# A change to a kernel

A Trainium2 kernel in raw Bass. Each change is traced through the code before it is run; then its result is given, and at the end why.

## The inputs

From the reference program:

~~~python
kernel_name = 'mk_flamingo_gated_d1_seqx_r4_1c551d'
~~~

The reference program's inputs, by name, type and shape:

~~~text
x: float32 [32, 128, 256]
ctx_768: float32 [32, 128, 192]
g_xattn: float32 [1]
g_ffn: float32 [1]
L0_xattn_Wq: float32 [256, 1024]
L0_xattn_Wk: float32 [192, 1024]
L0_xattn_Wv: float32 [192, 1024]
L0_xattn_Wo: float32 [1024, 256]
L0_xattn_bo: float32 [256]
L0_ffn_gate_w: float32 [8, 256]
L0_ffn_fc1_w: float32 [8, 1024, 256]
L0_ffn_fc1_b: float32 [8, 1, 1024]
L0_ffn_fc2_w: float32 [8, 1024, 256]
L0_ffn_fc2_b: float32 [8, 1, 256]
~~~

## The kernel

This version passes the check below. Parts that the changes do not touch are left out, as marked.

~~~python
import concourse.bass as bass
from concourse import mybir
from contextlib import ExitStack
P = 128
B, S, D, DE = 32, 128, 256, 192
HEADS, DH = 16, 64
INNER = HEADS * DH
E, H = 8, 1024
N = B * S
CAP = 2 * ((N + E - 1) // E)
EPS = 1e-5
SCALE = 1.0 / 8.0
GB = 4
NG = B // GB
TOK = GB * S
NP = HEADS // 2
DK = D // P
HALF = INNER // 2
R2 = DE - P
HK = H // P
# ... lines 21 to 27 stand in the diff
    eng.sem_inc(sem, 1)
class Route:
    def __init__(self, sb, tag, nb, u32):
# ... lines 31 to 33 left out
        self.mask, self.before = sb(f"mask{tag}", [P, 2, nb + 1, E]), sb(f"before{tag}", [P, 2, nb + 1, E])
# ... lines 35 to 37 left out
class Steps:
    def __init__(self, eng, sem):
        self.eng, self.sem, self.base, self.n = eng, sem, 0, 0
    def mark(self, ins):
        ins.then_inc(self.sem, 1)
        self.n += 1
        return self.n
    def after(self, n=None):
        self.eng.wait_ge(self.sem, self.base + (self.n if n is None else n))
# ... lines 47 to 65 stand in the diff
    with ExitStack() as keep:
        def sem(name):
            return keep.enter_context(nc.semaphore(name))
        fixed = keep.enter_context(nc.sbuf_tensor("fixed", [P, W + 2], f32))
        blank, tanh_g = fixed[:, 0:W], fixed[:, W:W + 2]
        taken = keep.enter_context(nc.sbuf_tensor("taken", [P, 2, 2, E], f32))
        ident = keep.enter_context(nc.sbuf_tensor("ident", [P, P], f32))
        first = keep.enter_context(nc.sbuf_tensor("first", [P, E, EH], f32))
        keep.enter_context(nc.sbuf_tensor("round_up", [P, ROUND_UP], f32))
        w1_raw = keep.enter_context(nc.sbuf_tensor("w1_raw", [P, DK, H], f32))
        w2_raw = keep.enter_context(nc.sbuf_tensor("w2_raw", [P, HK, D], f32))
        w1_split = [keep.enter_context(nc.sbuf_tensor(f"w1_split{n}", [P, DK, H], mybir.dt.float32r)) for n in range(2)]
        w2_split = [keep.enter_context(nc.sbuf_tensor(f"w2_split{n}", [P, HK, D], mybir.dt.float32r)) for n in range(2)]
        s_e0_lo = sem("e0_lo")
# ... lines 80 to 86 stand in the diff
    for _ in range(count):
        nc.tensor.matmul(bank[:, 0:rhs.shape[-1]], lhsT, rhs, start=True, stop=True)
def load_first_layer(sp, fc1T, e, w1_raw, done_sem):
    sp.dma_start(w1_raw[:, :, :], fc1T[bass.ds(e, 1), :, :].rearrange("o (k p) h -> p (o k) h", p=P)).then_inc(done_sem, 16)
def load_second_layer(sp, fc2, e, w2_raw, done_sem):
    sp.dma_start(w2_raw[:, :, :], fc2[bass.ds(e, 1), :, :].rearrange("o (k p) d -> p (o k) d", p=P)).then_inc(done_sem, 16)
# ... lines 93 to 105 stand in the diff
    wv_e = sb("wv_e", [P, INNER], f32r)
    v_sb = sb("v_sb", [P, 2, GB, HALF])
    xT_h, xT_l = sb("xT_h", [P, DK, TOK], f32r), sb("xT_l", [P, DK, TOK], f32r)
    c_h, c_l, c_d, c_t = ([sb(f"{n}{par}", [P, TOK], f32r) for par in range(2)] for n in ("c_h", "c_l", "c_d", "c_t"))
    c_raw = sb("c_raw", [P, 2, TOK])
    work = sb("work", [P, 2 * 1024])
    probs = [work[:, 0:1024].rearrange("p (s k) -> p s k", s=8), sb("probs_odd", [P, 2 * GB, P])]
# ... lines 113 to 117 left out
    pT = sb("pT", [P, 2, TOK])
    sb("line_up", [P, LINE_UP])
    aT_h, aT_l = sb("aT_h", [P, NP, TOK], f32r), sb("aT_l", [P, NP, TOK], f32r)
    packed = sb("packed", [P, GB, W])
# ... lines 122 to 130 left out
    shift1, shift2 = sb("shift1", [P, GB]), sb("shift2", [P, GB])
    minus_mean = sb("minus_mean", [P, GB])
# ... lines 133 to 136 left out
    route = Route(sb, "", GB, u32)
# ... lines 138 to 142 left out
    def ps(name):
        return ctx.enter_context(nc.psum_tensor(name, [P, TOK], f32))
    key_bank, value_bank, query_bank, out_bank = ps("key_bank"), ps("value_bank"), ps("query_bank"), ps("out_bank")
    score = [ps("score0"), ps("score1")]
    probT = [ps("probT0"), ps("probT1")]
    (
        s_consts, s_wo_in, s_c_in, s_x_in, s_xr_in, s_small_in, s_w_hi,
        s_w_lo, s_tanh, s_bias_o, s_blank, s_q_ready, s_k_ready, s_v_ready, s_s_ready, s_pt_ready,
        s_av_ready, s_o_ready, s_xt_ready, s_lg_ready, s_pr_ready, s_packed, s_f_ready, s_at_hi,
        s_f_hi, s_q_done, s_k_done, s_v_done, s_pt_done0, s_pt_done1, s_at_split, s_f_split, s_negmax,
        s_exp, s_p_ready, s_o_done, s_xa_done, s_xb_done, s_lg_done, s_pr_done, s_first_done, s_stats1,
# ... lines 154 to 160 stand in the diff
        "av_ready", "o_ready", "xt_ready", "lg_ready", "pr_ready", "packed", "f_ready", "at_hi",
        "f_hi", "q_done", "k_done", "v_done", "pt_done0", "pt_done1", "at_split", "f_split", "negmax",
        "exp", "p_ready", "o_done", "xa_done", "xb_done", "lg_done", "pr_done", "first_done", "stats1",
# ... lines 164 to 177 stand in the diff
        return misc_done(kinds[0], (u - 1) // NP) if kinds else (s_q_done, u)
    def last_bank(b):
        return (query_bank, value_bank, score[0], score[1])[b]
    def attended_bank(w):
        return key_bank if w == STEPS - 1 else out_bank
    @block.sync
    def _(sp):
        def load_x(g, dst, done_sem):
            sp.dma_start(rows[:, dst], x_v[:, bass.ds(g * GB, GB), :]).then_inc(done_sem, 16)
        def load_ctx(g):
            cols = bass.ds(g * TOK, TOK)
            sp.dma_start(c_raw[:, 0, :], ctxT[0:P, cols]).then_inc(s_c_in, 16)
            sp.dma_start(c_raw[0:R2, 1, :], ctxT[P:DE, cols]).then_inc(s_c_in, 16)
            sp.dma_start(c_raw[R2:P, 1, :], ctxT[P:DE, cols]).then_inc(s_c_in, 16)
# ... lines 192 to 198 left out
        for half in range(2):
            cols = slice(half * HALF, (half + 1) * HALF)
            load_kv(wv, wv_raw[half], half, s_wv_in[half])
            if half == 0:
                sp.dma_start(w1_raw[:, :, 0:P], wq[:, 0:P].rearrange("(k p) n -> p k n", p=P)).then_inc(s_pair_in, 16)
                sp.dma_start(wk_raw[0][:, 0:P], wk[0:P, 0:P]).then_inc(s_pair_in, 16)
                sp.dma_start(wk_raw[0][0:R2, HALF:HALF + P], wk[P:DE, 0:P]).then_inc(s_pair_in, 16)
                sp.dma_start(wk_raw[0][R2:P, HALF:HALF + P], wk[P:DE, 0:P]).then_inc(s_pair_in, 16)
                pair_cols = slice(P, HALF)
                sp.dma_start(w1_raw[:, :, pair_cols], wq[:, pair_cols].rearrange("(k p) n -> p k n", p=P)).then_inc(s_wq_in[0], 16)
                sp.dma_start(wk_raw[0][:, P:HALF], wk[0:P, pair_cols]).then_inc(s_wk_in[0], 16)
                sp.dma_start(wk_raw[0][0:R2, HALF + P:INNER], wk[P:DE, pair_cols]).then_inc(s_wk_in[0], 16)
                sp.dma_start(wk_raw[0][R2:P, HALF + P:INNER], wk[P:DE, pair_cols]).then_inc(s_wk_in[0], 16)
            else:
                sp.dma_start(w1_raw[:, :, cols], wq[:, cols].rearrange("(k p) n -> p k n", p=P)).then_inc(s_wq_in[1], 16)
                load_kv(wk, wk_raw[1], 1, s_wk_in[1])
        for k, (src, n) in enumerate(((g_x, 0), (g_f, 1))):
            sp.dma_start(tanh_g[:, n:n + 1], src.rearrange("(o n) -> o n", o=1).to_broadcast([P, 1])).then_inc(s_small_in, 16)
# ... lines 217 to 252 stand in the diff
        sp.wait_ge(s_x_in, 16 * NG)
        sp.wait_ge(s_c_in, 48 * NG)
    @block.gpsimd
    def _(pool):
# ... lines 257 to 278 left out
        nc.gpsimd.memset(blank[:, D + 1:W], 0.0).then_inc(s_blank, 1)
# ... lines 280 to 338 left out
        def row_ready(n):
            pool.wait_ge(s_xn2_ready, n)
# ... lines 341 to 344 left out
        def scatter(slots, rows_, j, b, landed=s_disp):
            pool.indirect_dma_start(
                out=disp[:, :], out_offset=bass.IndirectOffsetOnAxis(ap=slots[:, j, b:b + 1], axis=0),
                in_=rows_[:, b, :], in_offset=None, bounds_check=E * CAP - 1, oob_is_err=False).then_inc(landed, 16)
        def prepare(g):
            pool.wait_ge(s_disp_done, g)
            next_tokens()
            copy(packed[:, :, D], token[:, :]).then_inc(s_packed, 1)
            row_ready(g)
        def scatter_alone(g, j):
            for b in range(GB):
                pool.wait_ge(s_disp, 16 * (2 * GB * (g - 1) + GB * j + b))
                scatter(route.slots, packed, j, b)
        def scatter_last_but_one(g):
            for j in range(2):
                pool.wait_ge(s_disp, 16 * (2 * GB * (g - 1) + GB * j))
                for b in range(GB):
# ... lines 362 to 368 stand in the diff
        def iteration(g, has_prev, has_next):
            if has_prev:
                add_bias(g)
            if g > 1:
                prepare(g - 1)
                scatter_alone(g - 1, 0)
            if g == 0:
                split_ctx(1)
            if has_next:
                rstd(mv1, var1, rstd1, s_stats1, g + 2, s_rstd1)
            if g > 1:
                scatter_alone(g - 1, 1)
                dispatched(g - 1)
            if has_prev:
# ... lines 383 to 388 stand in the diff
            if g == NG - 1:
                add_bias(NG)
                prepare(g)
                scatter_last_but_one(g)
        def finish():
            next_tokens()
            copy(packed_last[0][:, :, D], token[:, 0:2]).then_inc(s_packed, 1)
            rstd(mv2, var2, rstd2, s_stats2, NG, s_rstd2, slice(0, 2))
            dispatched(NG - 1)
            copy(packed_last[1][:, :, D], token[:, 2:4]).then_inc(s_packed, 1)
            for h in range(2):
# ... lines 400 to 402 left out
                pool.sem_inc(s_beat, 1)
                if h == 0:
                    rstd(mv2, var2, rstd2, s_stats2, NG + 1, s_rstd2, slice(2, 4))
                else:
                    pool.wait_ge(s_second, 32)
                for b in range(2):
                    scatter(halves[h].slots, packed_last[h], 0, b)
                pool.sem_inc(s_beat, 1)
            pool.wait_ge(s_disp, 16 * (2 * GB * NG - 2))
            pool.sem_inc(s_disp_done, 1)
# ... lines 413 to 417 left out
    def _(pe):
# ... lines 419 to 453 left out
        def keys_rest(i):
            g, j = divmod(i, NP)
            c = slice(j * P, (j + 1) * P)
            mm(key_bank[:, :], wk_e[0:R2, c], c_d[g % 2][0:R2, :], start=False, stop=True).then_inc(s_k_ready, 1)
        def values_main(bank, i):
            g, n = divmod(i, NP)
            b, half = n % GB, n // GB
            cols, keys = slice(half * HALF, (half + 1) * HALF), slice(b * P, (b + 1) * P)
            if n == 0:
                pe.wait_ge(s_c_ready, g + 1)
            if i == GB:
                pe.wait_ge(s_w_rest, 1)
            mm(bank[:, :], c_h[g % 2][:, keys], wv_h[:, cols], start=True, stop=False)
            mm(bank[:, :], c_h[g % 2][:, keys], wv_l[:, cols], start=False, stop=False)
            mm(bank[:, :], c_l[g % 2][:, keys], wv_h[:, cols], start=False, stop=False)
            mm(bank[:, :], c_d[g % 2][:, keys], wv_d[:, cols], start=False, stop=False)
        def values_rest(bank, i):
            g, n = divmod(i, NP)
            b, half = n % GB, n // GB
            cols, keys = slice(half * HALF, (half + 1) * HALF), slice(b * P, (b + 1) * P)
            mm(bank[:, :], c_t[g % 2][R2:P, keys], wv_e[R2:P, cols], start=False, stop=True).then_inc(s_v_ready, 1)
        def front(bank, k):
            for b in range(GB):
                last = nc.tensor.transpose(bank[:, b * P:(b + 1) * P], xn[:, b, k * P:(k + 1) * P], ident[:, :])
            last.then_inc(s_f_ready, 1)
        def transpose_probs(w):
# ... lines 480 to 487 stand in the diff
        def weigh_values(w):
            g, j = divmod(w, NP)
            bank = attended_bank(w)
            pe.wait_ge(s_v_done, NP * g + GB * (j // GB + 1))
            pe.wait_ge(s_pt_done0, w + 1)
            pe.wait_ge(s_pt_done1, w + 1)
            for b in range(GB):
                for hh in range(2):
                    cols = slice((j % 4) * P + hh * DH, (j % 4) * P + (hh + 1) * DH)
                    last = mm(bank[hh * DH:(hh + 1) * DH, b * P:(b + 1) * P], v_sb[:, j // 4, b, cols],
                              pT[:, hh, b * P:(b + 1) * P], start=True, stop=True)
            last.then_inc(s_av_ready, 1)
# ... lines 500 to 509 left out
        def project_out(bank, g, b0):
            pe.wait_ge(s_w_rest, 4)
            pe.wait_ge(s_at_split, 8 * g - 1)
# ... lines 513 to 523 left out
        def ranks(bank, r, n):
# ... lines 525 to 527 left out
            pe.wait_ge(s_before, n)
            mm(o, ones[:, :], r.before[:, :, :, :].rearrange("p j b e -> p (j b e)"), start=False, stop=True).then_inc(s_pr_ready, 1)
        def misc(kind, bank, g):
            if kind in ("O0", "O1"):
                project_out(bank, g, 0 if kind == "O0" else 2)
            elif kind in ("XA", "XB"):
                pe.wait_ge(s_o_done, 2 * g)
                k = 0 if kind == "XA" else 1
                for b in range(GB):
                    last = nc.tensor.transpose(bank[:, b * P:(b + 1) * P], x1[:, b, k * P:(k + 1) * P], ident[:, :])
                last.then_inc(s_xt_ready, 1)
            elif kind == "LT":
                pe.wait_ge(s_xa_done, g)
                pe.wait_ge(s_xb_done, g)
                for k in range(DK):
                    for b in range(GB):
                        last = mm(bank[QUAD * b:QUAD * b + E, 0:P], gate_sb[:, k, :], xn2T[:, k, b * P:(b + 1) * P],
                                  start=(k == 0), stop=(k == DK - 1))
                last.then_inc(s_lt_ready, 1)
            elif kind == "LX":
                pe.wait_ge(s_lt_done, g)
                nc.tensor.transpose(bank[:, 0:P], logitsT[:, :], ident[:, :]).then_inc(s_lg_ready, 1)
            elif kind == "GC":
# ... lines 551 to 570 stand in the diff
                for b in batches:
                    o, t = last_bank(b)[:, 0:D], slice(b * P, (b + 1) * P)
                    mm(o, aT_h[:, j, t], wo_h[:, j, :], start=(j == 0), stop=False)
                    mm(o, aT_h[:, j, t], wo_l[:, j, :], start=False, stop=False)
                    last = mm(o, aT_l[:, j, t], wo_h[:, j, :], start=False, stop=(j == NP - 1))
# ... lines 576 to 584 stand in the diff
                keys_rest(0)
                pe.wait_ge(s_v_done, 1)
                values_main(value_bank, i)
                keys_main(1)
            else:
                if u + 1 < STEPS:
                    keys_main(u + 1)
                if i < STEPS:
                    pe.wait_ge(s_v_done, i)
                    values_main(value_bank, i)
# ... lines 595 to 616 stand in the diff
                weigh_values(w)
        def wait_warm(bank, count):
            keep_warm(nc, bank, wk_h[:, 0:P], wk_h[:, 0:TOK], count)
        def finish():
            def transpose_x1(half):
                pe.wait_ge(s_o_done, 2 * NG - 1 + half)
                pe.wait_ge((s_pt_done0, s_pt_done1)[half], 8 * NG)
# ... lines 624 to 628 left out
            def logits_half(half):
                pe.wait_ge(s_xa_done, NG + half)
                for b in (2 * half, 2 * half + 1):
                    for k in range(DK):
                        last = mm(out_bank[:, b * E:(b + 1) * E], xn2T[:, k, b * P:(b + 1) * P], gate_sb[:, k, :],
# ... lines 634 to 645 stand in the diff
            pe.wait_ge(s_exp, 16 * NG)
            project_pairs((0,), late)
            weigh_values(STEPS - 1)
            project_pairs((1, 2), late)
# ... lines 650 to 655 left out
            wait_warm(query_bank, 2)
            ranks(key_bank, halves[0], NG)
            wait_warm(query_bank, 8)
            transpose_x1(1)
            wait_warm(query_bank, 3)
            logits_half(1)
            wait_warm(query_bank, 5)
            pe.wait_ge(s_pr_done, NG)
            ranks(key_bank, halves[1], NG + 1)
            wait_warm(query_bank, 6)
            for i, count in ((2, 8), (3, 9), (4, 14)):
                pe.wait_ge(s_beat, i)
                wait_warm(query_bank, count)
            pe.wait_ge(s_disp_done, NG + 1)
            wait_warm(query_bank, 13)
# ... lines 671 to 674 left out
    def _(act):
        def high(out_, in_, scale=1.0):
            return nc.scalar.activation(out_, in_, ACT.Copy, scale=scale)
        act.wait_ge(s_c_in, 48)
        high(c_h[0][:, :], c_raw[:, 0, :]).then_inc(s_c0_hi, 1)
        act.wait_ge(s_consts, 1)
        high(c_t[0][:, :], c_raw[:, 1, :], lower_half[:, 0:1]).then_inc(s_c0_hi, 1)
        act.wait_ge(s_shift, 1)
        for b in range(GB):
            last = nc.scalar.activation(xn[:, b, :], xn[:, b, :], ACT.Identity, bias=shift1[:, b:b + 1], scale=rstd1[:, b:b + 1])
        last.then_inc(s_xn_ready, 1)
        act.wait_ge(s_pair_in, 64)
        high(wq_h[:, :, 0:P], w1_raw[:, :, 0:P])
        high(wk_h[:, 0:P], wk_raw[0][:, 0:P])
        high(wk_d[:, 0:P], wk_raw[0][:, HALF:HALF + P]).then_inc(s_w_hi, 1)
        for k in range(DK):
            act.wait_ge(s_f_ready, k + 1)
            high(xT_h[:, k, :], (query_bank, out_bank)[k][:, :]).then_inc(s_f_hi, 1)
        act.wait_ge(s_wq_in[0], 16)
        high(wq_h[:, :, P:HALF], w1_raw[:, :, P:HALF]).then_inc(s_w_hi, 1)
# ... lines 695 to 703 stand in the diff
                last = nc.scalar.activation(dst[:, i, 0:D], x1[:, b, :], ACT.Identity, bias=shift2[:, b:b + 1], scale=rstd2[:, b:b + 1])
            return last
        def gates():
            act.wait_ge(s_small_in, 64)
            nc.scalar.activation(tanh_g[:, :], tanh_g[:, :], ACT.Tanh).then_inc(s_tanh, 1)
        def attention_high(w):
            act.wait_ge(s_av_ready, w + 1)
# ... lines 711 to 716 stand in the diff
                                            bias=negmax[:, w % 2, c:c + 1], accum_out=sums[:, w % 2, c:c + 1])
            last.then_inc(s_exp, 1)
        def keys_out(i):
            act.wait_ge(s_k_ready, i + 1)
            high(k_sb[i % 2][:, :], key_bank[:, :]).then_inc(s_k_done, 1)
        def values_out(i):
            g, n = divmod(i, NP)
            act.wait_ge(s_v_ready, i + 1)
            if g > 0 and n % GB == 0:
                act.wait_ge(s_av_ready, NP * (g - 1) + GB * (n // GB + 1))
            high(v_sb[:, n // GB, n % GB, :], value_bank[:, :]).then_inc(s_v_done, 1)
        def step(u):
# ... lines 729 to 736 stand in the diff
            high(q_sb[:, :], query_bank[:, :], SCALE).then_inc(s_q_done, 1)
            if "XA" in kinds:
                act.wait_ge(s_xt_ready, 2 * g - 1)
                high(xn2T[:, 0, :], query_bank[:, :]).then_inc(s_xa_done, 1)
            if "LT" in kinds:
                act.wait_ge(s_lt_ready, g)
                high(logitsT[:, :], query_bank[:, 0:P]).then_inc(s_lt_done, 1)
            if "PR" in kinds:
# ... lines 745 to 756 stand in the diff
                keys_out(u + 1)
            if u + V_AHEAD < STEPS:
                values_out(u + V_AHEAD)
            if "PR" in kinds:
                normalise_x1((0, 1), packed[:, 0:2], s_shift2, g)
# ... lines 762 to 770 stand in the diff
            for k in range(DK):
                high(wq_h[:, k, :], w1_raw[:, k, :]).then_inc(s_e0_hi, 1)
            for half in range(2):
                act.wait_ge(s_xt_ready, 2 * (NG - 1) + 1 + half)
                high(xn2T[:, :, half * 2 * P:(half + 1) * 2 * P],
                     probT[half][:, :].rearrange("p (k t) -> p k t", k=DK)).then_inc(s_xa_done, 1)
                if half == 1:
                    act.wait_ge(s_o_ready, 2 * NG)
                    high(wo_h[:, :, :], w2_raw[:, :, :]).then_inc(s_e0_hi, 1)
                normalise_x1((2 * half, 2 * half + 1), packed_last[half], s_shift2, NG + half).then_inc(s_xn2_ready, 1)
# ... lines 781 to 786 left out
    def _(dve):
        me = Steps(dve, s_dve_self)
        V = nc.vector
        def low(out_, full, high_):
            return V.tensor_tensor(out_, full, high_.bitcast(f32), ALU.subtract)
# ... lines 792 to 869 left out
        def route_counts(r, n, bank):
# ... lines 871 to 874 left out
            V.tensor_tensor(taken[:, n % 2], pr[:, :, r.nb, :], taken[:, (n + 1) % 2], ALU.add).then_inc(s_pr_done, 1)
        def route_slots(r, n, landed):
            dve.wait_ge(s_pr_done, n)
            i = me.mark(V.tensor_tensor(r.place[:, 0:2], r.place[:, 0:2], r.mask[:, :, 0:r.nb, :], ALU.mult))
            i = me.mark(V.tensor_tensor(r.place[:, 2], r.mask[:, 1, 0:r.nb, :],
                                        taken[:, n % 2, 0, :].unsqueeze(1).to_broadcast([P, r.nb, E]), ALU.mult))
            me.after(i)
            i = me.mark(V.tensor_reduce(r.loc[:, :, :], r.place[:, :, :, :], axis=AX, op=ALU.add))
            me.after(i)
            i = me.mark(V.tensor_tensor(r.loc[:, 2, :], r.loc[:, 2, :], r.loc[:, 1, :], ALU.add))
            i = me.mark(V.tensor_tensor(r.slot[:, 0, :], r.slot[:, 0, :], r.loc[:, 0, :], ALU.add))
            i = me.mark(V.tensor_tensor(r.slot[:, 1, :], r.slot[:, 1, :], r.loc[:, 1, :], ALU.subtract))
            me.after(i)
            i = me.mark(V.tensor_scalar(r.late[:, :, :], r.loc[:, 0:3:2, :], float(CAP), BIG, ALU.is_ge, ALU.mult))
            me.after(i)
            if landed:
                dve.wait_ge(s_disp_done, landed)
            V.tensor_tensor(r.slots[:, :, :], r.slot[:, :, :], r.late[:, :, :], ALU.add).then_inc(s_slot_ready, 1)
        def attention_low(w):
            dve.wait_ge(s_at_hi, w + 1)
            low(aT_l[:, w % NP, :], attended_bank(w)[:, :], aT_h[:, w % NP, :]).then_inc(s_at_split, 1)
        def maxima(w):
            for hh in range(2):
                dve.wait_ge(s_s_ready, 2 * w + 1 + hh)
                V.tensor_reduce(negmax[:, w % 2, hh * GB:(hh + 1) * GB],
                                score[hh][:, :].rearrange("p (i k) -> p i k", i=GB), axis=AX, op=ALU.max,
# ... lines 901 to 908 stand in the diff
            n = me.mark(V.reciprocal(rsum[:, c], sums[:, w % 2, c]))
            me.after(n)
            V.tensor_tensor(probs[w % 2][:, c, :], probs[w % 2][:, c, :],
                            rsum[:, c].unsqueeze(2).to_broadcast([P, GB, P]), ALU.mult).then_inc(s_p_ready, 1)
        def residual_start(g):
            dve.wait_ge(s_xr_ready, g)
            if g > 1:
                dve.wait_ge(s_x1_out, 16 * g - 16)
                dve.wait_ge(s_xn2_ready, g - 1)
        def residual(g, bank, n):
            dve.wait_ge(s_o_ready, 2 * g - 1 + n)
            V.scalar_tensor_tensor(out=x1[:, 2 * n:2 * n + 2, :], in0=bank[:, :].rearrange("p (b d) -> p b d", b=2),
                                   scalar=tanh_g[:, 0:1], in1=xr[:, 2 * n:2 * n + 2, :], op0=ALU.mult,
                                   op1=ALU.add).then_inc(s_o_done, 1)
        def step(u):
            g, j = divmod(u, NP)
# ... lines 925 to 941 stand in the diff
            if has_next and j == (3, 4, 2)[min(g, 2)]:
                whole_stats(row_stats(xn, stats1, (2, 3)), stats1, mv1, s_stats1)
# ... lines 944 to 954 stand in the diff
                dve.wait_ge(s_tanh, 1)
                V.tensor_scalar(bias_o[:, :], bias_o[:, :], tanh_g[:, 0:1], None, ALU.mult).then_inc(s_bias_o, 1)
# ... lines 957 to 973 stand in the diff
                for k in range(DK):
# ... lines 975 to 984 stand in the diff
                scale_probs(STEPS - 1, hh)
            attention_low(STEPS - 2)
            probs_out(STEPS - 1)
            attention_low(STEPS - 1)
            residual_start(NG)
            def residual_half(half):
# ... lines 991 to 994 left out
                last.then_inc(s_o_done, 1)
            def stats_half(half):
                both = (2 * half, 2 * half + 1)
                dve.wait_ge(s_o_done, 2 * NG - 1 + half)
# ... lines 999 to 1008 left out
                    dve.wait_ge(s_disp_done, NG)
                gate_logits(halves[half], NG + half, both)
            def first_low(k):
# ... lines 1012 to 1018 stand in the diff
            route_slots(halves[0], NG, 0)
            stats_half(1)
            choose_half(1)
            route_counts(halves[1], NG + 1, key_bank)
            route_slots(halves[1], NG + 1, 0)
# ... lines 1024 to 1029 stand in the diff
            dve.wait_ge(s_first_done, 1)
        for u in range(STEPS):
            step(u)
        finish()
def experts(nc, ctx, block, sem, out_rows, disp, fc1T, fc1b, fc2, fc2b, shared):
    f32, f32r, i32, u32 = mybir.dt.float32, mybir.dt.float32r, mybir.dt.int32, mybir.dt.uint32
    ALU, ACT, AX = mybir.AluOpType, mybir.ActivationFunctionType, mybir.AxisListType.X
    def sb(name, shape, dt=f32):
        return ctx.enter_context(nc.sbuf_tensor(name, shape, dt))
    s_e0_lo, first, blank, taken, tanh_g, ident, w1_raw, w2_raw, w1_split, w2_split = shared
# ... lines 1040 to 1048 left out
    blocks = [sb(f"blocks_{n}", [P, DK, TOK]) for n in range(2)]
# ... lines 1050 to 1056 left out
    def ps(name):
        return ctx.enter_context(nc.psum_tensor(name, [P, TOK], f32))
# ... lines 1059 to 1083 left out
    def _(sp):
# ... lines 1085 to 1087 left out
        def step(e, nxt, par, first=False):
            if first:
                sp.wait_ge(s_e0_lo, 2)
                load_expert(sp, fc1T, fc2, nxt, w1_raw, w2_raw, s_w_in, s_w2_in)
            else:
                sp.wait_ge(s_w1_lo, e)
                load_first_layer(sp, fc1T, nxt, w1_raw, s_w_in)
                sp.wait_ge(s_w_lo, e)
                load_second_layer(sp, fc2, nxt, w2_raw, s_w2_in)
            if not first:
                sp.wait_ge(s_shares_b2, 2 * e)
            load_bias(nxt, 1 - par)
            for half in range(2):
                n = 2 * e + half
                sp.wait_ge(s_meta, n + 1)
                if n > 0:
                    sp.wait_ge(s_turned, 2 * n)
                load_rows(nxt, half)
# ... lines 1106 to 1130 left out
    def _(pool):
# ... lines 1132 to 1144 left out
        def step(e, par):
            for half in range(2):
                scatter(2 * e + half, e, par, half)
# ... lines 1148 to 1152 left out
        for done in scatters:
# ... lines 1154 to 1263 left out
        V = nc.vector
# ... lines 1265 to 1349 left out
~~~

## The check

Each version is built for the chip and then run in the instruction-level simulator with its race detector on. The run must end, and the outputs must be finite and agree with the reference within bounds. A version can fail by a data race, a semaphore race, a deadlock, NaN or inf, wrong values, a read of memory that it has not written, or a refusal by the build. The simulator fills memory that was never written with NaN and refuses most reads of bytes that still belong to an earlier tile.

## Change 1, to the kernel above

~~~diff
--- before.py
+++ after.py
@@ -21,7 +21,7 @@
 EH = CAP // P
 W = D + 2
 BIG = 65536.0
-V_AHEAD = 2
+V_AHEAD = 1
 ROUND_UP = (20480 - 18464) // 4
 LINE_UP = 64 // 4
 def pass_gate(eng, sem):
@@ -47,19 +47,20 @@
     def enter(self, base):
         self.base, self.n = base, 0
 STEPS = NG * NP
-MISC = {2: ["O0", "O1"], 3: ["XA", "XB"], 4: ["LT"], 5: ["LX"], 6: ["PR"]}
+MISC = {3: ["O0", "O1"], 4: ["XA", "XB"], 5: ["LT"], 6: ["LX"], 7: ["PR"]}
+BOUNCED = STEPS - 3
+BLANKS = 16
 QUAD = 32
 SQ = 32
 def misc_of(u):
     g, j = divmod(u, NP)
-    if j == NP - 1:
-        return ["FA", "FB"] if g < NG - 1 else []
     if g == 0:
         return ["GC"] if j == 5 else []
     return MISC.get(j, [])
 def gated_block(nc, x, ctxT, g_x, g_f, wq, wk, wv, wo, bo, gateT, fc1T, fc1b, fc2, fc2b, out):
     f32 = mybir.dt.float32
     disp = nc.dram_tensor("disp", [E * CAP, W], f32, kind="Internal").ap()
+    weights = nc.dram_tensor("weights", [2, 2, TOK, P], f32, kind="Internal").ap()
     x_v = x.rearrange("b p d -> p b d")
     out_v = out.rearrange("b p d -> p b d")
     out_rows = out.rearrange("b p d -> (b p) d")
@@ -80,7 +81,7 @@
         shared = (s_e0_lo, first, blank, taken, tanh_g, ident, w1_raw, w2_raw, w1_split, w2_split)
         block = keep.enter_context(nc.Block())
         with ExitStack() as ctx:
-            attention(nc, ctx, block, sem, x_v, out_v, disp, ctxT, g_x, g_f, wq, wk, wv, wo, bo, gateT, fc1T, fc2, shared)
+            attention(nc, ctx, block, sem, x_v, out_v, disp, weights, ctxT, g_x, g_f, wq, wk, wv, wo, bo, gateT, fc1T, fc2, shared)
         with ExitStack() as ctx:
             experts(nc, ctx, block, sem, out_rows, disp, fc1T, fc1b, fc2, fc2b, shared)
 def keep_warm(nc, bank, lhsT, rhs, count):
@@ -93,13 +94,14 @@
 def load_expert(sp, fc1T, fc2, e, w1_raw, w2_raw, done1, done2):
     load_first_layer(sp, fc1T, e, w1_raw, done1)
     load_second_layer(sp, fc2, e, w2_raw, done2)
-def attention(nc, ctx, block, sem, x_v, out_v, disp, ctxT, g_x, g_f, wq, wk, wv, wo, bo, gateT, fc1T, fc2, shared):
+def attention(nc, ctx, block, sem, x_v, out_v, disp, weights, ctxT, g_x, g_f, wq, wk, wv, wo, bo, gateT, fc1T, fc2, shared):
     f32, f32r, i32, u32 = mybir.dt.float32, mybir.dt.float32r, mybir.dt.int32, mybir.dt.uint32
     ALU, ACT, AX = mybir.AluOpType, mybir.ActivationFunctionType, mybir.AxisListType.X
     def sb(name, shape, dt=f32):
         return ctx.enter_context(nc.sbuf_tensor(name, shape, dt))
     s_e0_lo, first, blank, taken, tanh_g, ident, w1_raw, w2_raw, w1_split, w2_split = shared
     (wq_h, wq_l), (wo_h, wo_l) = w1_split, w2_split
+    blocks = [w1_raw[:, par, :].rearrange("p (h t) -> p h t", h=2) for par in range(2)]
     wk_h, wk_l, wk_d = (sb(n, [P, INNER], f32r) for n in ("wk_h", "wk_l", "wk_d"))
     wk_e = sb("wk_e", [P, INNER], f32r)
     wv_h, wv_l, wv_d = (sb(n, [P, INNER], f32r) for n in ("wv_h", "wv_l", "wv_d"))
@@ -154,7 +156,7 @@
         s_rstd1, s_xn_ready, s_stats2, s_rstd2, s_xn2_ready, s_mask_ready, s_gdiff, s_gexp,
         s_slot_ready, s_blank_out, s_disp, s_disp_done, s_c_ready, s_xr_ready, s_x1_out, s_w_rest,
         s_dve_self, s_pool_self, s_dve_gate, s_pool_gate, s_e0_in, s_c0_hi, s_e0_hi, s_gc_ready, s_gc_done,
-        s_shift, s_shift2, s_before, s_lt_ready, s_lt_done, s_second, s_minus_mean, s_pair_in, s_beat,
+        s_shift, s_shift2, s_before, s_lt_ready, s_lt_done, s_second, s_minus_mean, s_pair_in, s_beat, s_probs_out,
     ) = (sem("a_" + name) for name in (
         "consts", "wo_in", "c_in", "x_in", "xr_in", "small_in", "w_hi",
         "w_lo", "tanh", "bias_o", "blank", "q_ready", "k_ready", "v_ready", "s_ready", "pt_ready",
@@ -164,14 +166,15 @@
         "rstd1", "xn_ready", "stats2", "rstd2", "xn2_ready", "mask_ready", "gdiff", "gexp",
         "slot_ready", "blank_out", "disp", "disp_done", "c_ready", "xr_ready", "x1_out", "w_rest",
         "dve_self", "pool_self", "dve_gate", "pool_gate", "e0_in", "c0_hi", "e0_hi", "gc_ready", "gc_done",
-        "shift", "shift2", "before", "lt_ready", "lt_done", "second", "minus_mean", "pair_in", "beat",
+        "shift", "shift2", "before", "lt_ready", "lt_done", "second", "minus_mean", "pair_in", "beat", "probs_out",
     ))
+    s_store = [sem(f"a_store{hh}") for hh in range(2)]
+    s_blocks = [[sem(f"a_blocks{hh}{par}") for par in range(2)] for hh in range(2)]
     s_wv_in, s_wq_in, s_wk_in = ([sem(f"a_{n}_in{half}") for half in range(2)] for n in ("wv", "wq", "wk"))
     def misc_done(kind, g):
         return {
             "O0": (s_o_done, 2 * g - 1), "O1": (s_o_done, 2 * g), "XA": (s_xa_done, g), "XB": (s_xb_done, g),
             "LT": (s_lt_done, g), "LX": (s_lg_done, g), "PR": (s_pr_done, g), "GC": (s_gc_done, 1),
-            "FA": (s_f_split, 2 * g + 3), "FB": (s_f_split, 2 * g + 4),
         }[kind]
     def query_bank_free(u):
         kinds = misc_of(u - 1) if u else []
@@ -217,36 +220,60 @@
         sp.dma_start(bias_o[:, :], bo.rearrange("(o n) -> o n", o=1).to_broadcast([P, D])).then_inc(s_small_in, 16)
         sp.dma_start(gate_sb[:, :, :], gateT.rearrange("(k p) e -> p k e", p=P)).then_inc(s_small_in, 16)
         sp.dma_start(w2_raw[:, :, :], wo.rearrange("(j p) n -> p j n", p=P)).then_inc(s_wo_in, 16)
-        def iteration(g, nxt, has_prev):
-            if nxt is not None:
+        def bounce(w):
+            for hh in range(2):
+                sp.wait_ge(s_p_ready, 2 * w + hh + 1)
+                if w > 1:
+                    sp.wait_ge((s_pt_done0, s_pt_done1)[hh], w - 1)
+                sp.dma_start(weights[w % 2, hh].rearrange("(b p) k -> p b k", p=P),
+                             probs[w % 2][:, hh * GB:(hh + 1) * GB, :]).then_inc(s_store[hh], 16)
+            for hh in range(2):
+                sp.wait_ge(s_store[hh], 16 * (w + 1))
+                sp.sem_inc(s_probs_out, 1)
+                for q in range(P // SQ):
+                    sp.dma_start(blocks[w % 2][q * SQ:(q + 1) * SQ, hh, :].rearrange("s (t d) -> s t d", d=SQ),
+                                 weights[w % 2, hh][:, q * SQ:(q + 1) * SQ].rearrange("(t s) d -> s t d", s=SQ)).then_inc(
+                                     s_blocks[hh][w % 2], 16)
+        def step(u):
+            g, j = divmod(u, NP)
+            if u == 1:
+                sp.wait_ge(s_w_lo, 3)
+                sp.wait_ge(s_w_rest, 2)
+            if 0 < u <= BOUNCED:
+                bounce(u - 1)
+            if g > 0 and j == 0:
+                if g > 1:
+                    sp.wait_ge(s_o_done, 2 * g - 2)
+                load_x(g - 1, 1, s_xr_in)
+            if g < NG - 1 and j == 0:
                 sp.wait_ge(s_f_ready, 2 * g + 2)
-                load_x(nxt, 0, s_x_in)
-            if g < NG - 2:
+                load_x(g + 1, 0, s_x_in)
+            if g < NG - 2 and j == (4, 1)[min(g, 1)]:
                 sp.wait_ge(s_c_ready, g + 2)
                 load_ctx(g + 2)
-            if has_prev:
-                if not isinstance(g, int) or g > 1:
-                    sp.wait_ge(s_o_done, 2 * g - 2)
-                load_x(g - 1, 1, s_xr_in)
+            if 1 <= u <= BLANKS:
+                sp.wait_ge(s_blank, 1)
+                rows_of = slice((u - 1) * E * CAP // BLANKS, u * E * CAP // BLANKS)
+                sp.dma_start(disp[rows_of, :].rearrange("(t p) w -> p t w", p=P),
+                             blank[:, :].unsqueeze(1).to_broadcast([P, E * CAP // BLANKS // P, W])).then_inc(s_blank_out, 16)
+            if u == BLANKS + 2:
+                sp.wait_ge(s_w_rest, 4)
+                load_second_layer(sp, fc2, 0, w2_raw, s_e0_in)
+            if g > 0 and j == 5:
                 store(g - 1, g)
+            if g == NG - 1 and j == 5:
+                sp.wait_ge(s_o_done, 2 * NG - 2)
+                load_x(NG - 1, 1, s_xr_in)
         def store(g, whole):
             sp.wait_ge(s_stats2, whole)
             sp.dma_start(out_v[:, bass.ds(g * GB, GB), :], x1).then_inc(s_x1_out, 16)
         sp.wait_ge(s_c_ready, 1)
         load_ctx(1)
-        iteration(0, 1, False)
-        sp.wait_ge(s_blank, 1)
-        sp.dma_start(disp.rearrange("(t p) w -> p t w", p=P),
-                     blank[:, :].unsqueeze(1).to_broadcast([P, E * CAP // P, W])).then_inc(s_blank_out, 16)
-        iteration(1, 2, True)
-        sp.wait_ge(s_w_lo, 3)
-        sp.wait_ge(s_w_rest, 4)
-        load_expert(sp, fc1T, fc2, 0, w1_raw, w2_raw, s_e0_in, s_e0_in)
-        for g in range(2, NG - 1):
-            iteration(g, g + 1, True)
-        iteration(NG - 1, None, True)
-        sp.wait_ge(s_o_done, 2 * NG - 2)
-        load_x(NG - 1, 1, s_xr_in)
+        for u in range(STEPS):
+            step(u)
+        for done in (s_pt_done0, s_pt_done1):
+            sp.wait_ge(done, BOUNCED)
+        load_first_layer(sp, fc1T, 0, w1_raw, s_e0_in)
         store(NG - 1, NG + 1)
         sp.wait_ge(s_x1_out, 16 * NG)
         sp.wait_ge(s_disp_done, NG + 1)
@@ -362,7 +389,7 @@
                     scatter(route.slots, packed, j, b)
         def dispatched(g):
             if isinstance(g, int) and g == 0:
-                pool.wait_ge(s_blank_out, 16)
+                pool.wait_ge(s_blank_out, 16 * BLANKS)
             else:
                 pool.wait_ge(s_disp, 16 * 2 * GB * g)
             pool.sem_inc(s_disp_done, 1)
@@ -383,6 +410,7 @@
                 rstd(mv2, var2, rstd2, s_stats2, g, s_rstd2)
             if g < NG - 2:
                 pool.wait_ge(s_k_ready, NP * (g + 1))
+                pool.wait_ge(s_v_ready, NP * (g + 1))
                 split_ctx(g + 2)
             if g == 0:
                 dispatched(0)
@@ -480,8 +508,6 @@
             for hh in range(2):
                 pe.wait_ge(s_p_ready, 2 * w + hh + 1)
                 pe.wait_ge((s_pt_done0, s_pt_done1)[hh], w)
-                if hh == 1 and w % NP == NP - 2 and w < STEPS - 2:
-                    pe.wait_ge(*misc_done("FB", w // NP))
                 for b in range(GB):
                     last = nc.tensor.transpose(probT[hh][:, b * P:(b + 1) * P], probs[w % 2][:, hh * GB + b, :], ident[:, :])
                 last.then_inc(s_pt_ready, 1)
@@ -551,20 +577,15 @@
                 pe.wait_ge(s_small_in, 64)
                 mm(bank[:, 0:E], ones[:, :], gate_sb[:, 0, :], start=True, stop=False)
                 mm(bank[:, 0:E], ones[:, :], gate_sb[:, 1, :], start=False, stop=True).then_inc(s_gc_ready, 1)
-            elif kind == "PR":
+            else:
                 ranks(bank, route, g)
-            else:
-                if kind == "FA":
-                    pe.wait_ge(s_xn_ready, g + 2)
-                front(bank, 0 if kind == "FA" else 1)
         keep_warm(nc, key_bank, ident[:, :], ident[:, :], 22)
         pe.wait_ge(s_xn_ready, 1)
         front(query_bank, 0)
         front(out_bank, 1)
         pe.wait_ge(s_w_lo, 1)
-        for i, bank in ((0, value_bank), (1, key_bank)):
-            values_main(bank, i)
-            values_rest(bank, i)
+        values_main(value_bank, 0)
+        values_rest(value_bank, 0)
         def project_pairs(pairs, batches):
             for j in pairs:
                 pe.wait_ge(s_at_split, STEPS - NP + j + 1)
@@ -576,9 +597,7 @@
                     if j == NP - 1 and b % 2 == 1:
                         last.then_inc(s_o_ready, 1)
         def step(u):
-            kinds, w, i = misc_of(u), u - 2, u + V_AHEAD
-            if w >= 0:
-                transpose_probs(w)
+            kinds, w, i = misc_of(u), u - 3, u + V_AHEAD
             query(u)
             if u == 0:
                 keys_main(0)
@@ -595,22 +614,23 @@
             if kinds:
                 pe.wait_ge(s_q_done, u + 1)
                 misc(kinds[0], query_bank, u // NP)
-            if kinds[1:] == ["FB"]:
-                pe.wait_ge(s_pt_done1, w + 1)
-                misc("FB", probT[1], u // NP)
-            elif kinds[1:]:
+            if kinds[1:]:
                 pe.wait_ge(s_at_split, w)
                 misc(kinds[1], out_bank, u // NP)
+            if u % NP == NP - 1 and u + 1 < STEPS:
+                pe.wait_ge(s_xn_ready, u // NP + 2)
+                for k in range(DK):
+                    front(probT[k], k)
             if u + 1 < STEPS:
                 keys_rest(u + 1)
             else:
                 pe.wait_ge(s_v_done, STEPS)
-                project_pairs((0, 1, 2, 3), (1,))
+                project_pairs((0, 1, 2), (1,))
             if i < STEPS:
                 values_rest(value_bank, i)
             scores(u)
             if w >= 0:
-                if kinds[1:] and kinds[1] != "FB":
+                if kinds[1:]:
                     pe.wait_ge(*misc_done(kinds[1], u // NP))
                 else:
                     pe.wait_ge(s_at_split, w)
@@ -634,12 +654,17 @@
                                   start=(k == 0), stop=(k == DK - 1))
                 last.then_inc(s_lg_ready, 1)
             early, late = (0, 1), (2, 3)
+            transpose_probs(STEPS - 3)
+            project_pairs((3,), (1,))
+            pe.wait_ge(s_pr_done, NG - 1)
+            project_pairs((0, 1), (0,))
+            pe.wait_ge(s_at_split, STEPS - 3)
+            weigh_values(STEPS - 3)
+            project_pairs((2, 3), (0,))
             transpose_probs(STEPS - 2)
-            project_pairs((0, 1), (0,))
-            project_pairs((4,), (1,))
+            project_pairs((4,), early)
             pe.wait_ge(s_at_split, STEPS - 2)
             weigh_values(STEPS - 2)
-            project_pairs((2, 3, 4), (0,))
             project_pairs((5,), early)
             transpose_probs(STEPS - 1)
             project_pairs((6,), early)
@@ -695,9 +720,8 @@
         act.wait_ge(s_wk_in[0], 48)
         high(wk_h[:, P:HALF], wk_raw[0][:, P:HALF])
         high(wk_d[:, P:HALF], wk_raw[0][:, HALF + P:INNER]).then_inc(s_w_hi, 1)
-        for b, bank in enumerate((value_bank, key_bank)):
-            act.wait_ge(s_v_ready, b + 1)
-            high(v_sb[:, 0, b, :], bank[:, :]).then_inc(s_v_done, 1)
+        act.wait_ge(s_v_ready, 1)
+        high(v_sb[:, 0, 0, :], value_bank[:, :]).then_inc(s_v_done, 1)
         def normalise_x1(batches, dst, ready, n):
             act.wait_ge(ready, n)
             for i, b in enumerate(batches):
@@ -711,6 +735,10 @@
             high(aT_h[:, w % NP, :], attended_bank(w)[:, :]).then_inc(s_at_hi, 1)
         def exponentials(w, hh):
             act.wait_ge(s_negmax, 2 * w + 1 + hh)
+            if 1 < w < BOUNCED + 2:
+                act.wait_ge(s_probs_out, 2 * (w - 2) + hh + 1)
+            elif w > 1:
+                act.wait_ge(s_pt_ready, 2 * (w - 2 - BOUNCED) + hh + 1)
             for b in range(GB):
                 c = hh * GB + b
                 last = nc.scalar.activation(probs[w % 2][:, c, :], score[hh][:, b * P:(b + 1) * P], ACT.Exp,
@@ -729,8 +757,8 @@
             g, kinds = u // NP, misc_of(u)
             if u > 0:
                 exponentials(u - 1, 0)
-            if u > 2:
-                attention_high(u - 3)
+            if u > 3:
+                attention_high(u - 4)
             if u > 0:
                 exponentials(u - 1, 1)
             act.wait_ge(s_q_ready, u + 1)
@@ -745,12 +773,12 @@
                 act.wait_ge(s_gdiff, g)
                 act.wait_ge(s_disp_done, g)
                 nc.scalar.activation(packed[:, :, D + 1], route.gdiff[:, :], ACT.Exp).then_inc(s_gexp, 1)
-            if g > 0 and u % NP == NP - 1:
-                normalise_x1((2, 3), packed[:, 2:4], s_shift2, g).then_inc(s_xn2_ready, 1)
-            if "FA" in kinds:
+            if g > 1 and u % NP == 0:
+                normalise_x1((2, 3), packed[:, 2:4], s_shift2, g - 1).then_inc(s_xn2_ready, 1)
+            if u % NP == NP - 1 and g < NG - 1:
                 for k in range(DK):
                     act.wait_ge(s_f_ready, 2 * g + 3 + k)
-                    high(xT_h[:, k, :], (query_bank, probT[1])[k][:, :]).then_inc(s_f_hi, 1)
+                    high(xT_h[:, k, :], probT[k][:, :]).then_inc(s_f_hi, 1)
             if u == 0:
                 keys_out(0)
             if u + 1 < STEPS:
@@ -762,9 +790,11 @@
             if u == 1:
                 gates()
         def finish():
+            attention_high(STEPS - 4)
+            exponentials(STEPS - 1, 0)
             attention_high(STEPS - 3)
-            for hh in range(2):
-                exponentials(STEPS - 1, hh)
+            exponentials(STEPS - 1, 1)
+            normalise_x1((2, 3), packed[:, 2:4], s_shift2, NG - 1).then_inc(s_xn2_ready, 1)
             attention_high(STEPS - 2)
             attention_high(STEPS - 1)
             act.wait_ge(s_e0_in, 32)
@@ -901,8 +931,14 @@
                                 negate=True).then_inc(s_negmax, 1)
         def probs_out(w):
             for hh, pt_done in enumerate((s_pt_done0, s_pt_done1)):
-                dve.wait_ge(s_pt_ready, 2 * w + 1 + hh)
+                dve.wait_ge(s_pt_ready, 2 * (w - BOUNCED) + 1 + hh)
                 V.tensor_copy(pT[:, hh, :], probT[hh][:, :]).then_inc(pt_done, 1)
+        def turn_probs(w):
+            if w > 0:
+                dve.wait_ge(s_av_ready, w)
+            for hh, pt_done in enumerate((s_pt_done0, s_pt_done1)):
+                dve.wait_ge(s_blocks[hh][w % 2], 16 * (P // SQ) * (w // 2 + 1))
+                V.transpose(pT[:, hh, :], blocks[w % 2][:, hh, :]).then_inc(pt_done, 1)
         def scale_probs(w, hh):
             c = slice(hh * GB, (hh + 1) * GB)
             dve.wait_ge(s_exp, 2 * w + 1 + hh)
@@ -925,17 +961,17 @@
             has_prev, has_next = g > 0, g < NG - 1
             if u > 0:
                 maxima(u - 1)
-            if has_prev and j == 6:
+            if has_prev and j == 7:
                 route_masks(route, g)
-            if u > 1:
-                probs_out(u - 2)
-            if has_prev and j == 6:
+            if has_prev and j == 7:
                 route_before(route, g)
                 gate_logits(route, g, slice(0, GB))
             if u > 0:
                 scale_probs(u - 1, 0)
+            if u > 3:
+                attention_low(u - 4)
             if u > 2:
-                attention_low(u - 3)
+                turn_probs(u - 3)
             if has_next and j == (2, 3, 1)[min(g, 2)]:
                 dve.wait_ge(s_x_in, 16 * g + 32)
                 row_stats(xn, stats1, (0, 1))
@@ -944,11 +980,11 @@
             if has_next and j == (5, 5, 4)[min(g, 2)]:
                 dve.wait_ge(s_rstd1, g + 2)
                 normalise(xn, xn, mv1, rstd1, s_xn_ready)
-            if has_prev and j == 3:
+            if has_prev and j == 4:
                 dve.wait_ge(s_o_done, 2 * g)
                 whole_stats(row_stats(x1, stats2, (2, 3)), stats2, mv2, s_stats2)
-            if has_prev and j == 7:
-                route_slots(route, g, g)
+            if g > 1 and j == 0:
+                route_slots(route, g - 1, g - 1)
             if u > 0:
                 scale_probs(u - 1, 1)
             if u == 4:
@@ -957,17 +993,17 @@
             if has_next and j == NP - 1:
                 for k in range(DK):
                     dve.wait_ge(s_f_hi, 2 * g + 3 + k)
-                    low(xT_l[:, k, :], (query_bank, probT[1])[k][:, :], xT_h[:, k, :]).then_inc(s_f_split, 1)
-            if has_prev and j == 2:
+                    low(xT_l[:, k, :], probT[k][:, :], xT_h[:, k, :]).then_inc(s_f_split, 1)
+            if has_prev and j == 3:
                 residual_start(g)
                 residual(g, query_bank, 0)
                 dve.wait_ge(s_o_done, 2 * g - 1)
                 row_stats(x1, stats2, (0, 1))
                 residual(g, out_bank, 1)
-            if has_prev and j == 3:
+            if has_prev and j == 4:
                 dve.wait_ge(s_xt_ready, 2 * g)
                 V.tensor_copy(xn2T[:, 1, :], out_bank[:, :]).then_inc(s_xb_done, 1)
-            if has_prev and j == 5:
+            if has_prev and j == 6:
                 route_logits(route, g, query_bank[:, 0:P].rearrange("p (b c) -> p b c", b=GB)[:, :, 0:E])
             if g == 0 and j == 5:
                 dve.wait_ge(s_gc_ready, 1)
@@ -975,10 +1011,13 @@
                     last = V.scalar_tensor_tensor(out=gate_sb[:, k, :], in0=query_bank[:, 0:E], scalar=-1.0 / D, in1=gate_sb[:, k, :],
                                                   op0=ALU.mult, op1=ALU.add)
                 last.then_inc(s_gc_done, 1)
-            if has_prev and j == 6:
+            if has_prev and j == 7:
                 route_counts(route, g, query_bank)
         def finish():
             maxima(STEPS - 1)
+            probs_out(STEPS - 3)
+            attention_low(STEPS - 4)
+            route_slots(route, NG - 1, NG - 1)
             probs_out(STEPS - 2)
             attention_low(STEPS - 3)
             for hh in range(2):
@@ -1012,7 +1051,6 @@
                 dve.wait_ge(s_e0_hi, k + 1)
                 return low(wq_l[:, k, :], w1_raw[:, k, :], wq_h[:, k, :])
             residual_half(0)
-            first_low(0)
             stats_half(0)
             choose_half(0)
             route_counts(halves[0], NG, key_bank)
@@ -1024,6 +1062,7 @@
             V.tensor_tensor(first[:, :, :], rank[:, :, :],
                             taken[:, (NG + 1) % 2, 0, :].unsqueeze(2).to_broadcast([P, E, EH]), ALU.is_lt).then_inc(s_first_done, 1)
             dve.wait_ge(s_disp_done, NG + 1)
+            first_low(0)
             first_low(1).then_inc(s_e0_lo, 1)
             dve.wait_ge(s_e0_hi, 3)
             low(wo_l[:, :, :], w2_raw[:, :, :], wo_h[:, :, :]).then_inc(s_e0_lo, 1)
~~~

### Trace

1. The hunks, in order.
   - `V_AHEAD` goes from 2 to 1.
   - `MISC` shifts one step later. `BOUNCED` = 61 and `BLANKS` = 16 are new. FA/FB leave `misc_of`.
   - DRAM `weights` [2,2,512,128] and `blocks` (views of `w1_raw`) are new, as are `s_probs_out`, `s_store` and `s_blocks`.
   - SP's per-group `iteration` becomes a per-step `step(u)` holding `bounce`, the x and context loads, 16 blank chunks and the expert loads.
   - Pool's `dispatched(0)` waits for `16 * BLANKS`, and `split_ctx` gains a `s_v_ready` wait.
   - PE drops transposes for w < 61, moves `front` to `probT`, and `weigh_values` lags by 3.
   - ACT's exponentials wait on `s_probs_out` or `s_pt_ready`. Its attention and normalise steps move.
   - DVE gains `turn_probs`, and the routing and residual steps move one step later.

2. Is the bounced layout right? The load gives `blocks[32q+s, 32t+d] = weights[32t+s, 32q+d]`. A transpose in 32×32 blocks puts that at `pT[32q+d, 32t+s]`, which is key by token. The Trainium skill's Vector engine page says this path transposes 32×32 blocks and goes to SBUF. The store writes row `b*128+p`, which is the token. The layout is right. Each row of `blocks` is 1024 fp32 cut in 2×512, which matches `pT[:, hh, :]`.

3. Do the new buffers race?
   - The store for w=2 waits for pt_done ≥ 1, so turn 0 has run. Turn 0 waited for `s_blocks` = 64, all four loads, so DRAM slot 0 and `blocks[0]` are both free.
   - The loads wait for `s_store[hh]` = 16(w+1), with one store per semaphore in flight. That is the full-count wait the DMA page of the Trainium skill asks for.
   - `s_blocks[hh][par]` gets 64 per w. The next user of that parity is issued only after the turn, so no partial count is shared.
   - Exponentials(w) for w = 2 to 62 wait for `s_probs_out` ≥ 2(w-2)+hh+1, after the store has read that probs half. For w=63 the wait is pt_ready hh+1, the transpose of w=61.
   - These close.

4. The switch at the end. `bounce(u-1)` runs for u = 1..61, so w = 0..60. `turn_probs(u-3)` for u ≤ 63 covers w = 0..60. `finish` transposes 61, 62 and 63, and `probs_out(61)` waits for pt_ready 1 and 2, counted from zero. `transpose_probs(61)` waits for pt_done 61, given by turns 0..60. `load_first_layer` waits for pt_done 61 on both halves before overwriting `w1_raw`. The counts agree.

5. `w1_raw` at u=1: `s_w_lo` 3 and `s_w_rest` 2 guard the wq staging. The lines that increment `s_w_rest` are left out, so whether 2 covers the second wq half cannot be settled here.

6. Lag of 3: at PE step u, `weigh_values(u-3)` needs turn u-3, which DVE does in step u after av_ready u-3, given by PE step u-1. `attention_low(u-4)` at DVE step u needs at_hi u-3, from ACT's `attention_high(u-4)`. With the residual at j=3, u=8g+3 gives `attention_low(8g-1)` just before, which suits `project_out`. No cycle here.

7. Context split: Pool iteration 0 waits for k_ready and v_ready 8, given by PE step 6 (keys_rest(7), then values_rest(7)). Context 2 is loaded at SP u=4 after c_ready 2. This is reachable.

8. Blank chunks, size. 8192 rows / 16 = 512 rows, or 4 tiles of 128, each incrementing `s_blank_out` by 16. All rows are covered, and the total of 256 equals the new `16 * BLANKS`. The count matches, but when does it arrive? Chunk u-1 goes out in SP `step(u)`, after `if 0 < u <= BOUNCED: bounce(u - 1)`. The last chunk therefore goes out at u=16, after `bounce(15)`, which waits for `s_p_ready` 31 and 32. Those come from `scale_probs(15, ...)` in DVE step 16.

9. Who waits for all 256? Pool's `iteration(0)` ends with `if g == 0: dispatched(0)`, and `dispatched` now does `pool.wait_ge(s_blank_out, 16 * BLANKS)`. Pool's instructions come from one in-order stream, so nothing of `iteration(1)` begins until SP has passed u=16. Does DVE need anything from `iteration(1)` before step 16?
   - `iteration(1)` holds `add_bias(1)` (under `has_prev`) and `rstd(mv1, var1, rstd1, s_stats1, g + 2, s_rstd1)`, which yields the third `s_rstd1`. Iteration 0's call answers stats 2.
   - DVE step 13 (g=1, j=5, from `(5, 5, 4)[min(g, 2)]`) does `dve.wait_ge(s_rstd1, g + 2)`, that is 3.
   - DVE step 11 (g=1, j=3) does `residual_start(1)`, with `dve.wait_ge(s_xr_ready, 1)`. By name that is `add_bias(1)`'s result, though its body is left out.

10. Running it by hand. If DVE stops at u=11, it has already done `scale_probs(10, 0)` and `scale_probs(10, 1)`, so p_ready is 22. SP finishes `bounce(10)` and sends its eleventh chunk, making `s_blank_out` 176 at most. SP step 12 then waits for p_ready 23 in `bounce(11)`. Should step 11 get through, the stop is at u=13. `scale_probs(12, 0)` precedes the rstd1 wait, so p_ready is 25. SP stands in `bounce(12)` waiting for 26, with 12 chunks and 192 sent. In both cases 192 or less is below 256. Pool waits on SP, SP on DVE, and DVE on Pool.

11. Could anything break the cycle? The earlier code sent the whole blank as one DMA after SP's `iteration(0)`, tied only to `s_blank`, so 16 arrived without DVE reaching group 1. Now chunks 12 to 16 sit behind bounces of group 1. No other printed line increments `s_blank_out`. The calls of Pool's `iteration` are left out, but its g arguments and flags fit only ascending order, with `finish` after. The initial rstd1 is count 1 and iteration 0's is count 2, matching `rstd`'s `g + 2` argument and DVE's wait for 2 in group 0. The cycle stands.

12. Remaining places: `front(probT[k], k)` waits for xn_ready g+2, and `probT` is otherwise idle until w=61. ACT and DVE read it under f_ready and f_hi. `route_slots(g-1)` at u=8g needs disp_done g-1, from Pool iteration g-1. For g=2 that is again `dispatched(0)`, too late to matter after the stop at u=11 or 13. The second-layer load at u=18 is not reached.

13. Weighing: the layout, the bounce semaphores and the bank reuse close. One unseen guard is `s_w_rest` 2. The wait for 256 blank increments inside Pool's iteration 0 forms a cycle on every schedule, through `s_rstd1` 3 and probably already through `s_xr_ready` 1. The forecast is a hang around step 11 to 13, with no output produced.

Verdict before the run: it deadlocks (chance of passing: 5 in 100).

### Result

The version deadlocked.

~~~text
DeadlockException: Deadlock detected!
simulate(): machine quiescent with 5 timeline(s) still parked — deadlock:
  Core 0: DVE waits for PL, PL waits for SP, SP waits for DVE.
  Core 0: DVE is stuck at I-7680 (EventSemaphore, just before kernel.py:956): a_xr_ready (Sem156) is 0 and must be >= 1. PL I-1409 (TensorTensor, kernel.py:359) would add 1, but comes 5 instructions after I-1403, where PL is stuck; 7 more instructions would add to it.
  Core 0: PL is stuck at I-1403 (EventSemaphore, just before kernel.py:359): a_blank_out (Sem152) is 176 and must be >= 256. SP I-333 (DMACopy, kernel.py:257) would add 16, but comes 14 instructions after I-315, where SP is stuck; 4 more instructions would add to it.
  Core 0: SP is stuck at I-315 (EventSemaphore, just before kernel.py:228): a_p_ready (Sem135) is 22 and must be >= 23. DVE I-7694 (TensorTensor, kernel.py:947) would add 1, but comes 8 instructions after I-7680, where DVE is stuck; 105 more instructions would add to it.
  Core 0: PE is stuck at I-2572 (EventSemaphore, just before kernel.py:523): a_o_done (Sem136) is 0 and must be >= 2. DVE I-7681 (TensorScalarPtr, kernel.py:956) would add 1, but comes 1 instruction after I-7680, where DVE is stuck; 15 more instructions would add to it.
  Core 0: ACT is stuck at I-6219 (EventSemaphore, just before kernel.py:744): a_negmax (Sem133) is 22 and must be >= 23. DVE I-7688 (TensorReduce, kernel.py:929) would add 1, but comes 5 instructions after I-7680, where DVE is stuck; 105 more instructions would add to it.
~~~

## Trying a fix

Steps 8 to 10 of the trace found this cycle: Pool's `dispatched(0)` holds at `a_blank_out` 176 of 256, SP in `bounce(11)` at `a_p_ready` 22 of 23, and DVE step 11 at `a_xr_ready` 0 of 1. All blank chunks must leave before group 1 needs Pool again.

~~~diff
--- before.py
+++ after.py
@@ -50,5 +50,5 @@
 MISC = {3: ["O0", "O1"], 4: ["XA", "XB"], 5: ["LT"], 6: ["LX"], 7: ["PR"]}
 BOUNCED = STEPS - 3
-BLANKS = 16
+BLANKS = 8
 QUAD = 32
 SQ = 32
@@ -257,5 +257,5 @@
                 sp.dma_start(disp[rows_of, :].rearrange("(t p) w -> p t w", p=P),
                              blank[:, :].unsqueeze(1).to_broadcast([P, E * CAP // BLANKS // P, W])).then_inc(s_blank_out, 16)
-            if u == BLANKS + 2:
+            if u == 2 * BLANKS + 2:
                 sp.wait_ge(s_w_rest, 4)
                 load_second_layer(sp, fc2, 0, w2_raw, s_e0_in)
~~~

Eight chunks of 1024 rows cover all 8192, and the wait becomes 128. The last leaves at SP step 8 after `bounce(7)`, which needs only DVE step 8, ahead of the waits for `s_xr_ready` and the third `s_rstd1`. The second-layer load stays at step 18. Later steps now run for the first time: the shifted routing, the switch at w = 61 and left-out guards may hide a second fault, though the printed counts agree. Chance of passing: 73 in 100.

The patched version passed the check.

The pass confirms that the cycle is gone and that the steps after it hold no fault the check finds; it was not run on a chip. The patch cures the fault: the full count still guards `dispatched(0)`. It gives up half the chunks, each now 1024 rows. The forecast's "needs only DVE step 8" fits `bounce(7)`, but SP also waits for `s_f_ready` 4 before the last chunk. Both edits ran together, so neither is proven alone.

## Why change 1 failed

The rule comes from the code and the message: waits on in-order streams that form a cycle never end. Before the change the whole blank was one DMA after SP's `iteration(0)`, with its own wait only for `s_blank`, so no group 1 result of DVE stood before it. A chip would hang too, since the debugging page of the Trainium skill names unsatisfiable semaphore waits as a cause of hangs; not run there.

The trace in hindsight. Steps 8 to 10 decided it. Step 10's figures for a stop at u=11 match the message.

Two details off the deciding path are wrong: step 1 puts the expert loads in `step(u)`, but `load_first_layer` comes after the loop, and step 12's "from Pool iteration g-1" fails for g=2, where `dispatched(0)` stands in iteration 0.

Step 9 rested on a left-out line, taking `s_xr_ready` to be `add_bias(1)`'s result; the message fits it by placing a Pool TensorTensor that would add 1 after the stuck wait. The order of Pool's `iteration` calls, inferred in step 11, fits too.

Step 5 left a doubt about `s_w_rest` 2. The patched version keeps that wait and passed with the race detector on, so the check finds no race there. Step 12 named no second fault, and the pass showed none.

To carry over. When one DMA is cut into chunks issued behind other waits on a queue, find for the last chunk what its issuer must wait for, and check that the engine awaiting the full count does not itself hold that up.
